# A change to a kernel

A Trainium2 kernel in raw Bass. Each change is traced through the code before it is run; then its result is given, and at the end why.

## The inputs

From the reference program:

~~~python
kernel_name = 'mk_gnn_ffn_d2_gnn_r16_b7a4e7'
~~~

The reference program's inputs, by name, type and shape:

~~~text
x: float32 [6250, 256]
src: int32 [100000]
dst: int32 [100000]
edge_attr_64: float32 [100000, 64]
L0_gnn_W_fc: float32 [256, 256]
L0_gnn_W_e: float32 [64, 256]
L0_gnn_attn_h: float32 [8, 32]
L0_gnn_attn_e: float32 [8, 32]
L0_gnn_attn_t: float32 [8, 32]
L0_gnn_bias: float32 [8, 32]
L0_ffn_sW1: float32 [256, 256]
L0_ffn_sb1: float32 [256]
L0_ffn_sW2: float32 [256, 128]
L0_ffn_sb2: float32 [128]
L0_ffn_sW3: float32 [128, 256]
L0_ffn_sb3: float32 [256]
L0_ffn_eW1: float32 [4, 256, 128]
L0_ffn_eb1: float32 [4, 128]
L0_ffn_eW2: float32 [4, 128, 64]
L0_ffn_eb2: float32 [4, 64]
L0_ffn_eW3: float32 [4, 64, 256]
L0_ffn_eb3: float32 [4, 256]
L0_ffn_gW: float32 [256, 4]
L0_ffn_gb: float32 [4]
L1_gnn_W_src: float32 [256, 256]
L1_gnn_gamma: float32 [256]
L1_gnn_beta: float32 [256]
L1_ffn_router_w: float32 [32, 256]
L1_ffn_router_b: float32 [32]
L1_ffn_W1: float32 [32, 256, 64]
L1_ffn_b1: float32 [32, 64]
L1_ffn_W2: float32 [32, 64, 256]
L1_ffn_b2: float32 [32, 256]
~~~

## The kernel

This version passes the check below. Parts that the changes do not touch are left out, as marked.

~~~python
from contextlib import ExitStack, contextmanager
import concourse.bass as bass
from concourse import mybir
fp32 = mybir.dt.float32
bf16 = mybir.dt.bfloat16
i32 = mybir.dt.int32
u32 = mybir.dt.uint32
ALU = mybir.AluOpType
ACT = mybir.ActivationFunctionType
AX = mybir.AxisListType
P = 125
N, E, D = 6250, 100000, 256
NT = N // P
EP = 128
ES = 784
EA = EP * ES
EF = E // ES
EL = E - EF * ES
KD = D // 128
# ... lines 20 to 24 left out
NR = N + 2 + EP
QB = 112
UT = 16
# ... lines 28 to 31 left out
LOW = -1.0e30
# ... lines 33 to 35 left out
ds = bass.ds
PARTS = (slice(0, 112), slice(112, P))
def hold(eng, sem, value, pace):
    eng.wait_ge(sem, value)
    eng.sem_inc(pace, 1)
# ... lines 41 to 54 left out
def program(nc, x, src, dst, edge_attr, W_fc, W_e, attn_h, attn_e, attn_t, bias, sW1, sb1, sW2, sb2, sW3, sb3,
            eW1, eb1, eW2, eb2, eW3, eb3, gW, gb, W_src, gamma, beta, router_w, router_b, W1, b1, W2, b2, out):
    ctx = ExitStack()
    def dram(name, shape, dt=fp32):
        return nc.dram_tensor(name, shape, dt, kind="Internal").ap()
    FT = dram("ft_rows", (N, D + H0))
    ETD = dram("et_rows", (N, H0))
    STARTD = dram("et_at_starts", (EA, H0))
    PRED = dram("score_parts", (EA, H0))
    CONTD = dram("edge_goes_on", (EA,))
    RANKD = dram("edge_rank", (EA,))
# ... lines 66 to 68 left out
    with ctx:
        def sb(stack, name, shape, dt=fp32):
            return stack.enter_context(nc.sbuf_tensor(name, shape, dt))
        def ps(stack, name, shape, dt=fp32):
            return stack.enter_context(nc.psum_tensor(name, shape, dt))
# ... lines 74 to 77 left out
        def gather_sem(name):
            return ctx.enter_context(nc.semaphore(name))
        @contextmanager
        def phase():
            with ExitStack() as stack:
                current.append((stack, []))
                yield
                with nc.Block() as block:
                    @block.sync
                    def _(sp):
                        for one in current[-1][1]:
                            sp.sem_clear(one)
# ... lines 90 to 92 left out
        sem.gather = lambda name, n=1: [gather_sem(f"{name}{k}") for k in range(n)]
        pace = {e: ctx.enter_context(nc.semaphore(f"pace_{e}")) for e in ("pe", "act", "dve", "pool", "sp")}
        MEAN = sb(ctx, "MEAN", [P, NT])
        RSTD = sb(ctx, "RSTD", [P, NT])
        ST = sb(ctx, "ST", [P, NT * 6])
        ident = sb(ctx, "ident", [128, 128])
        iota = sb(ctx, "iota", [128, 128])
        below = sb(ctx, "below", [128, 128])
        ones = sb(ctx, "ones", [1, 128])
        epsc = sb(ctx, "epsc", [128, 1])
        DEG = sb(ctx, "DEG", [P, NT])
        RDEG = sb(ctx, "RDEG", [P, NT])
        FIRSTI = sb(ctx, "FIRSTI", [P, NT], i32)
        RANKI = sb(ctx, "RANKI", [P, NT], i32)
# ... lines 107 to 112 stand in the diff
            X = sb(s, "X0", [P, NT * D])
            constants(nc, sem, ident, iota, below, ones, epsc)
# ... lines 115 to 124 stand in the diff
            add_attention(nc, sb, sem, sems, pace, x, RSUMD, RANKI, bias, X, ST)
            norm_stats(nc, sb, sem, "b", X, ST, MEAN, RSTD, epsc)
            gated_experts(nc, sb, ps, sem, sems, pace, sW1, sb1, sW2, sb2, sW3, sb3, eW1, eb1, eW2, eb2, eW3, eb3,
                          gW, gb, X, ST, MEAN, RSTD, ident, ones)
        with phase(), ExitStack() as s:
# ... lines 130 to 133 left out
            ACC = sb(s, "ACC1", [128, KD * NR])
            sum_segments(nc, sb, ps, sem, sems, pace, "b", XND, iota, SRCT, RELT, BASEI, ACC)
            rank_rows(nc, sb, ps, sem, sems, pace, "b", ident, W_src, ACC, RSUMD)
        M1 = sb(ctx, "M1", [128, KD, NE * EH])
        M2 = sb(ctx, "M2", [EH + 1, NE, D])
        with phase():
            mean_layer(nc, sb, ps, sem, sems, pace, RSUMD, RANKI, RDEG, gamma, beta, W1, W2, b2, M1, M2, X, ST, MEAN, RSTD,
                       ident, epsc)
        PAY = sb(ctx, "PAY", [P, NT, PW])
        POSI = sb(ctx, "POSI", [P, NT], i32)
        TE1 = sb(ctx, "TE1", [1, TL], i32)
        TE2 = sb(ctx, "TE2", [1, TL], i32)
        with phase():
            norm_stats(nc, sb, sem, "d", X, ST, MEAN, RSTD, epsc)
            route_tokens(nc, sb, ps, sem, sems, router_w, router_b, X, MEAN, RSTD, ident, iota, below, ones, PAY, POSI, TE1, TE2)
            expert_tiles(nc, sb, ps, sem, sems, SORTD, PAY, POSI, TE1, TE2, M1, b1, M2, ident, out)
def constants(nc, sem, ident, iota, below, ones, epsc):
    set0 = sem("const_set")
    with nc.Block() as block:
        @block.gpsimd
        def _(pool):
            nc.gpsimd.memset(ident[:, :], 0.0).then_inc(set0, 1)
# ... lines 156 to 165 left out
def norm_stats(nc, sb, sem, tag, X, ST, MEAN, RSTD, epsc, rows=False):
    stats_done, sd_done = sem(f"stats_done_{tag}"), sem(f"sd_done_{tag}")
    with ExitStack() as s:
        MV = sb(s, f"MV{tag}", [P, NT, 2])
        SD = sb(s, f"SD{tag}", [P, NT])
        with nc.Block() as block:
# ... lines 172 to 185 left out
            def _(act):
                act.wait_ge(stats_done, 1)
                nc.scalar.activation(SD[:, :], MV[:, :, 1], ACT.Sqrt, bias=epsc[0:P, :]).then_inc(sd_done, 1)
def row_stats(nc, ST, X, i):
    nc.vector.bn_stats(ST[:, ds(i * 6, 6)], X[:, ds(i * D, D)])
def embed_nodes(nc, sb, ps, sem, sems, pace, x, W_fc, attn_h, attn_t, X, ST, MEAN, RSTD, ident, epsc, FT, ETD):
    x_in, w_in = sem("x_in"), sem("w_in")
    with ExitStack() as s:
# ... lines 194 to 230 left out
        with nc.Block() as block:
# ... lines 232 to 241 left out
            def _(pe):
                pe.sem_inc(xn_free, 2)
# ... lines 244 to 249 left out
                def rest(g, k, more):
# ... lines 251 to 253 left out
                    pe.sem_inc(xn_free, 1)
# ... lines 255 to 263 left out
            def _(act):
                act.sem_inc(row_ready, 2)
                def copy(g, k):
                    hold(act, t_ready, g + 1, pace["act"])
                    nc.scalar.activation(xnT[k][:, :], pT[k][:, 0:GT * KD * P], ACT.Copy).then_inc(xT_ready, 1)
                def rest(g, k, more):
# ... lines 270 to 273 left out
                    nc.scalar.activation(row[k][:, 0, :], pF[k][0][0:P, 0:WX], ACT.Copy)
                    nc.scalar.activation(row[k][:, 1, :], pF[k][1][0:P, 0:WX], ACT.Copy).then_inc(row_ready, 1)
                alternate(act, NGR, copy, rest)
            @block.sync
            def _(sp):
                for k in range(2):
                    sp.sem_inc(stored[k], 32)
# ... lines 281 to 283 left out
                        sp.dma_start(to[:, ds(g * GT, GT), :], row[k][:, :, a:b]).then_inc(stored[k], 16)
                alternate(sp, NGR, lambda g, k: None, store)
# ... lines 286 to 292 stand in the diff
        V = sb(s, "V", [EP, ES * H0])
        F = sb(s, "F", [EP, ES * H0])
# ... lines 295 to 297 left out
        with ExitStack() as t:
            QI = sb(t, "QI", [QB, ES // QB, EP], i32)
            QF = sb(t, "QF", [QB, ES // QB, EP])
# ... lines 301 to 316 left out
            with nc.Block() as block:
                @block.sync
                def _(sp):
# ... lines 320 to 329 left out
                    sp.dma_start(DXI[1:EP, 0:1], dv[:, ES - 1:ES], allow_slow_non_contiguous=True).then_inc(ld, 16)
                    sp.dma_start(DXI[0:EF - 1, ES + 1:ES + 2], dv[1:EF, 0:1], allow_slow_non_contiguous=True).then_inc(ld, 16)
                    sp.dma_start(DXI[EF - 1:EF, ES + 1:ES + 2], dl[:, 0:1]).then_inc(ld, 16)
                    sp.dma_start(QI[:, 0:NB, :], src[0:NB * QB * EP].rearrange("(b q p) -> q b p", q=QB, p=EP)).then_inc(ld, 16)
# ... lines 334 to 338 left out
                    sp.dma_start(STARTD.rearrange("(p j) h -> p (j h)", j=ES), F[:, :]).then_inc(zero_in, 16)
                    sp.wait_ge(zero_in, 16)
                @block.vector
                def _(dve):
# ... lines 343 to 368 left out
                    for b in range(ES // QB):
                        dve.wait_ge(qt, b + 1)
                        nc.vector.tensor_copy(SRCT[:, b * QB:(b + 1) * QB], pQ[0:EP, 0:QB]).then_inc(qc, 1)
                @block.tensor
                def _(pe):
                    pe.wait_ge(prep, 2)
                    for b in range(ES // QB):
                        if b:
                            pe.wait_ge(qc, b)
                        nc.tensor.transpose(pQ[0:EP, 0:QB], QF[:, b, :], ident[0:QB, 0:QB]).then_inc(qt, 1)
# ... lines 379 to 381 left out
            hot, hot_free = sems("hot", 2), sems("hot_free", 2)
            ev = edge_attr[0:EF * ES, :].rearrange("(p j) d -> p (j d)", j=ES)
            el = edge_attr[EF * ES:E, :].rearrange("(o j) d -> o (j d)", o=1)
            with nc.Block() as block:
                @block.sync
                def _(sp):
                    for c in range(NCH):
# ... lines 389 to 394 left out
                        else:
                            sp.sem_inc(e_in[k], 16)
                @block.tensor
                def _(pe):
                    for k in range(2):
                        pe.sem_inc(e_free[k], 1)
                        pe.sem_inc(hot_free[k], 1)
                        pe.sem_inc(sc_free[k], 1)
                    nc.tensor.matmul(pH[0:P, 0:NT], ZB[:, 0:P], ZB[:, 0:NT], start=True, stop=False,
                                     skip_group_check=True)
                    def chunk(g, k):
# ... lines 406 to 417 left out
                        pe.sem_inc(e_free[k], 1)
# ... lines 419 to 430 left out
                def _(act):
                    def chunk(g, k):
                        hold(act, tr[k], g + 1, pace["act"])
                        nc.scalar.activation(eT[k][:, 0:4 * EP], pE[k][:, 0:4 * EP], ACT.Copy)
                        nc.scalar.activation(eT[k][:, 4 * EP:8 * EP], pX[k][:, 0:4 * EP], ACT.Copy).then_inc(cp[k], 1)
                        hold(act, sc[k], g + 1, pace["act"])
                        nc.scalar.activation(V[:, ds((g * 2 + k) * (C * H0), C * H0)], pS[k][:, 0:C * H0],
                                             ACT.Copy).then_inc(sc_free[k], 1)
# ... lines 439 to 443 left out
                def _(dve):
                    def chunk(g, k):
# ... lines 446 to 451 left out
                        last.then_inc(hot[k], 1)
# ... lines 453 to 461 left out
            with nc.Block() as block:
                @block.vector
                def _(dve):
# ... lines 465 to 481 left out
                    for n, to in enumerate((FIRSTI, RANKI)):
# ... lines 483 to 489 left out
        with ExitStack() as t:
# ... lines 491 to 494 left out
            C0 = sb(t, "C0", [EP, H0])
            OFF = sb(t, "OFF", [EP, 1])
# ... lines 497 to 502 stand in the diff
            in_, c0_in, v_done, out_ = sem("starts_in"), sem.gather("c0_in")[0], sem("parts_done"), sem("parts_out")
            c_done, rtot, rpre, rk_done = sem("cont_done"), sem("rank_totals"), sem("rank_prefix"), sem("ranks_done")
            rk_out, rq_in, rq_done, rt, rtc = (sem("ranks_out"), sem("ranks_in"), sem("ranks_rel"), sem("ranks_T"),
# ... lines 506 to 508 left out
            with nc.Block() as block:
                @block.gpsimd
                def _(pool):
                    pool.dma_start(ETS[:, :], ETD.rearrange("(p i) h -> p (i h)", i=NT)).then_inc(et_in, 16)
                    pool.wait_ge(et_in, 16)
                    for i in range(NT):
                        pool.indirect_dma_start(STARTD[:, :], bass.IndirectOffsetOnAxis(ap=FIRSTI[:, i:i + 1], axis=0),
                                                ETS[:, i * H0:(i + 1) * H0], None,
                                                bounds_check=EA - 1, oob_is_err=False).then_inc(st, 16)
                    pool.indirect_dma_start(C0[:, :], None, ETD[:, :],
                                            bass.IndirectOffsetOnAxis(ap=DXI[:, 1:2], axis=0)).then_inc(c0_in, 16)
                @block.sync
                def _(sp):
                    sp.wait_ge(c_done, 1)
                    sp.dma_start(CONTD.rearrange("(p j) -> p j", j=ES), CONT[:, :]).then_inc(out_, 16)
                    sp.wait_ge(rk_done, 1)
                    sp.dma_start(RANKD.rearrange("(p j) -> p j", j=ES), RK[:, :]).then_inc(rk_out, 16)
                    sp.wait_ge(rk_out, 16)
# ... lines 527 to 532 stand in the diff
                    sp.dma_start(PRED.rearrange("(p j) h -> p (j h)", j=ES), V[:, :]).then_inc(out_, 16)
                    sp.wait_ge(out_, 32)
                @block.tensor
                def _(pe):
                    pe.wait_ge(rtot, 1)
                    nc.tensor.matmul(pR[0][:, 0:1], below[:, :], TOTR[:, :], start=True, stop=True).then_inc(rpre, 1)
                    for b in range(ES // QB):
# ... lines 540 to 550 stand in the diff
                    nc.vector.tensor_tensor_scan(RK[:, :], ONE[:, :], RK[:, :], 0.0, ALU.mult, ALU.add)
                    dve.drain()
                    nc.vector.tensor_copy(TOTR[:, :], RK[:, ES - 1:ES]).then_inc(rtot, 1)
                    dve.wait_ge(rpre, 1)
# ... lines 555 to 561 stand in the diff
                    for b in range(ES // QB):
                        last = nc.vector.tensor_scalar(RQ[:, b, :], RQ[:, b, :], OFFQ[:, b:b + 1], None, ALU.subtract)
# ... lines 564 to 584 stand in the diff
        SC = sb(s, "SCT", [EP, H0, UT])
        CT = sb(s, "CTU", [128, EP + 1])
        PEN = sb(s, "PENU", [128, EP + 1])
# ... lines 588 to 594 left out
        Q = sb(s, "Qends", [128, 7, UT])
        QS = sb(s, "QS", [H0, 7 * UT])
        MR = sb(s, "MR", [H0, UT + 1])
# ... lines 598 to 605 stand in the diff
        BU1 = sb(s, "BU1", [128, 1])
        WP = sb(s, "WP", [H0, UT + 1])
        AL = [sb(s, f"AL{k}", [128, 2, KD, UT]) for k in range(SL)]
# ... lines 609 to 612 left out
        NBK = 4
        pA = [ps(s, f"apA{m}", [128, 512]) for m in range(NBK)]
        MQ, SQ, FQ, GQ, CQ, PQ, WQ = range(7)
        ld, sel, sel2 = sem("parts_in"), sem("sel_set"), sem("sel_T")
        with nc.Block() as block:
            @block.sync
            def _(sp):
                cv = CONTD.rearrange("(c m j) -> m c j", m=UT, j=EP)
# ... lines 621 to 624 left out
            def _(pool):
                for one in (HSEL, HSELT):
                    nc.gpsimd.memset(one[:, :], 1.0).then_inc(sel, 1)
# ... lines 628 to 630 left out
                for one, pat, base, mul in ((HSEL, [[-UT, H0]], 0, 1), (HSEL, [[UT, H0]], UT - 1, -1),
                                            (HSELT, [[1, 128]], 0, -UT), (HSELT, [[-1, 128]], UT - 1, UT)):
                    nc.gpsimd.affine_select(out=one[:, :], in_=one[:, :], compare_op=ALU.is_ge, fill=0.0,
# ... lines 634 to 641 left out
                nc.gpsimd.iota(BU[:, :], pattern=[[-1, UT]], base=0, channel_multiplier=1,
                               allow_small_or_imprecise_dtypes=True).then_inc(sel2, 1)
            @block.vector
            def _(dve):
                nc.vector.memset(CONTU[:, NCH * EP:NCH * EP + 1], 0.0)
                nc.vector.memset(ACC[:, :], 0.0)
# ... lines 648 to 654 stand in the diff
                nc.vector.memset(TR[:, :], 1.0)
                dve.wait_ge(sel2, 1)
                dve.drain()
                for h in range(H0):
                    nc.vector.scalar_tensor_tensor(MSEL[:, :], BU[:, :], float(h * UT), MSEL[:, :], ALU.is_equal, ALU.add)
                    dve.drain()
                nc.vector.tensor_copy(pL[0:EP, 256:256 + EP], iota[0:EP, 0:EP])
# ... lines 662 to 666 left out
        g_in, pre_in = sem.gather("arows", SL), sems("pre_in", SL)
# ... lines 668 to 673 left out
        hot, hot_free, w_ready = sem("ahot"), sem("ahot_free"), sem("aweighted")
        fc_ready, val_ready = sems("firsts_ready", 2), sems("firsts_done", 2)
        prod, pfree = sems("aprod", NBK), sems("abank_free", NBK)
# ... lines 677 to 681 left out
        with nc.Block() as block:
            @block.gpsimd
            def _(pool):
                for t in range(ES):
# ... lines 686 to 688 left out
                    pool.indirect_dma_start(G[c % SL][:, m, :], None, FT[:, :],
                                            bass.IndirectOffsetOnAxis(ap=SRCT[:, t:t + 1], axis=0)
                                            ).then_inc(g_in[c % SL], 16)
            @block.sync
            def _(sp):
                pv = PRED.rearrange("(t p) h -> p t h", p=EP)
                def load(c, k, i, more=True):
                    hold(sp, pre_free, c + 1, pace["sp"])
                    sp.dma_start(PRE[k][:, :, :], pv[:, ds(c * UT, UT), :]).then_inc(pre_in[k], 16)
                sp.sem_inc(pre_free, SL)
                rotate(sp, NCH, SL, lambda c, k, i: None, load)
            @block.scalar
            def _(act):
                regs = [[act.alloc_register(f"abase{h}_{m}") for m in range(HT)] for h in range(2)]
                acc = ACC[:, :].rearrange("p (c r) -> p c r", c=KD)
                def penalties(c):
                    nc.scalar.activation(CT[:, :], CONTU[:, ds(c * EP, EP + 1)], ACT.Copy)
                    nc.scalar.activation(PEN[:, :], CONTU[:, ds(c * EP, EP + 1)], ACT.Identity, bias=LOWC[:, :],
                                         scale=-LOW).then_inc(pen_ready, 1)
# ... lines 708 to 713 left out
                def first(c, k, i):
                    act.sem_inc(fc_ready[1], 1)
# ... lines 716 to 718 left out
                def finish(h, n):
                    hold(act, val_ready[h], n, pace["act"])
                    for j in range(HT):
                        r = act.snap(regs[h][j], min_val=0, max_val=N + 1)
                        nc.scalar.activation(acc[:, :, ds(r, 1)], VAL[h][:, :, j:j + 1], ACT.Copy)
                def rest(c, k, i, more):
                    steps = {3: exponentials, 9: chain}
                    for h in range(2):
                        act.load(regs[h], BASEI[0:1, ds(c * UT + h * HT, HT)])
                        for j in range(HT):
                            m = h * HT + j
                            if more and m in steps:
                                steps[m](c + 1)
# ... lines 732 to 742 stand in the diff
                            finish(1, c + 1)
                    if not (isinstance(c, int) and c + 2 >= NCH):
                        penalties(c + 2)
                    finish(0, c + 1)
                act.load(regs[1], BASEI[0:1, 0:HT])
                rotate(act, NCH, SL, first, rest)
                finish(1, NCH + 1)
            @block.tensor
            def _(pe):
                pe.sem_inc(g_free, SL * WG)
                pe.sem_inc(hot_free, SL)
                for b in range(NBK):
                    pe.sem_inc(pfree[b], 1)
                def scores(c):
                    hold(pe, e_ready, c + 1, pace["pe"])
                    nc.tensor.transpose(pU[:, 0:EP], SC[:, :, :].rearrange("p h m -> p (h m)"),
                                        ident[0:EP, 0:EP]).then_inc(u_ready, 1)
# ... lines 760 to 763 left out
                def own_shares(c):
                    hold(pe, s_ready, c + 1, pace["pe"])
                    nc.tensor.matmul(pQ[:, 128:128 + UT], HSELT[:, :], R["be"][:, :], start=True, stop=True).then_inc(bu_ready, 1)
# ... lines 767 to 772 left out
                def attention(c):
                    hold(pe, a_ready, c + 1, pace["pe"])
                    nc.tensor.transpose(pV[0:EP, 0:128], U["a"][:, :], ident[:, :]).then_inc(at_ready, 1)
# ... lines 776 to 778 left out
                def rest(c, k, i, more):
                    steps = {0: scores, 8: ends}
                    hold(pe, hot, c * 2 + 2, pace["pe"])
                    for m in range(UT):
                        if more and m in steps:
                            steps[m](c + 1)
                        b = m % NBK
                        if m % WB == 0:
# ... lines 787 to 793 stand in the diff
                            hold(pe, prod[b], c * CPB + m // NBK + 1, pace["pe"])
                            pe.sem_inc(g_free, 1)
                    pe.sem_inc(hot_free, 1)
# ... lines 797 to 800 left out
                rotate(pe, NCH, SL, first, rest)
            @block.vector
            def _(dve):
                def scores(c, k, i):
                    hold(dve, g_in[k], i * (16 * UT) + 16 * UT, pace["dve"])
                    hold(dve, pre_in[k], i * 16 + 16, pace["dve"])
                    nc.vector.tensor_tensor(SC[:, :, :].rearrange("p h m -> p m h"), G[k][:, :, D:RW], PRE[k][:, :, :], ALU.add)
                    dve.drain()
                    dve.sem_inc(pre_free, 1)
                    nc.vector.scalar_tensor_tensor(SC[:, :, :], SC[:, :, :], SLOPE, SC[:, :, :], ALU.mult,
                                                   ALU.max).then_inc(e_ready, 1)
# ... lines 812 to 818 stand in the diff
                def maxima(c):
                    hold(dve, u_ready, c + 1, pace["dve"])
# ... lines 821 to 829 left out
                def sums(c):
# ... lines 831 to 864 left out
                def joint_shares(c):
# ... lines 866 to 868 left out
                    nc.vector.tensor_tensor(R["sb"][:, :], ends_of(GQ), XA[:, 1, :], ALU.mult)
# ... lines 870 to 884 left out
                    nc.vector.tensor_tensor(R["an"][:, :], R["tn"][:, :], R["sn"][:, :], ALU.mult).then_inc(s_ready, 1)
# ... lines 886 to 894 left out
                def weight(c, k, n):
# ... lines 896 to 898 left out
                    v = G[k][:, m:m + WB, 0:D].rearrange("p m (h d) -> p m h d", d=HD)
                    nc.vector.tensor_tensor(v, v, pV[0:EP, 0:128].rearrange("p (h m) -> p h m", m=UT)[:, :, m:m + WB].rearrange("p h m -> p m h").unsqueeze(3)
                                            .to_broadcast([EP, WB, H0, HD]), ALU.mult).then_inc(w_ready, 1)
                def shares_before(c, k):
                    hold(dve, su_ready, c + 1, pace["dve"])
                    nc.vector.tensor_copy(AL[k][:, :, :, :],
                                          pL[:, 0:2 * KD * UT].rearrange("p (n f m) -> p n f m", f=KD, m=UT))
# ... lines 906 to 914 stand in the diff
                                                            VAL[1 - h][:, f, HT - 1:HT], ALU.mult, ALU.add)
                    last.then_inc(val_ready[h], 1)
                def first(c, k, i):
# ... lines 918 to 920 left out
                    sums(c)
# ... lines 922 to 925 left out
                def rest(c, k, i, more):
# ... lines 927 to 936 left out
                    firsts(c + 1, (k - 1) % SL, 1)
                    if more:
                        sums(n)
# ... lines 940 to 947 left out
                        attention(n)
                rotate(dve, NCH, SL, first, rest)
# ... lines 950 to 999 stand in the diff
                    dve.sem_inc(pfree[m], 1)
                nc.vector.memset(ACC[:, :], 0.0)
# ... lines 1002 to 1018 stand in the diff
        col = [sb(s, f"col{tag}{k}", [128, KD * P]) for k in range(K)]
        row = [sb(s, f"rrow{tag}{k}", [P, D]) for k in range(K)]
# ... lines 1021 to 1025 left out
        with nc.Block() as block:
            @block.scalar
            def _(act):
                v = ACC[:, :].rearrange("p (c r) -> p c r", c=KD)
                for k in range(K):
                    act.sem_inc(t_ready[k], 1)
                with act.Fori(0, NT // K) as g:
                    for k in range(K):
                        hold(act, t_ready[k], g + 1, pace["act"])
                        nc.scalar.activation(col[k][:, :].rearrange("p (c r) -> p c r", c=KD),
                                             v[:, :, ds((g * K + k) * P, P)], ACT.Copy).then_inc(c_ready[k], 1)
# ... lines 1037 to 1053 left out
            def _(dve):
                for k in range(K):
                    dve.sem_inc(r_ready[k], 1)
# ... lines 1057 to 1062 left out
            def _(sp):
                if weight is not None:
                    sp.dma_start(W[:, :, :], weight.rearrange("(k p) n -> p k n", p=128)).then_inc(w_in, 16)
                for k in range(K):
                    sp.sem_inc(r_out[k], 16)
# ... lines 1068 to 1073 left out
def add_attention(nc, sb, sem, sems, pace, x, RSUMD, RANKI, bias, X, ST):
    K = 5
    b_in = sem("bias_in")
    with ExitStack() as s:
# ... lines 1078 to 1080 left out
        y_in, y_free, idx_ready = sem.gather("y_in", 2), sems("y_free", 2), sems("yidx_ready", 2)
        with nc.Block() as block:
            @block.sync
            def _(sp):
# ... lines 1085 to 1087 left out
                sp.dma_start(BI[:, :], bias.rearrange("h d -> (h d)").partition_broadcast(P)).then_inc(b_in, 16)
                sp.wait_ge(b_in, 48)
            @block.gpsimd
            def _(pool):
                with pool.Fori(0, NT // (2 * K)) as g:
                    for k in range(2):
                        hold(pool, y_free[k], g + 1, pace["pool"])
                        nc.gpsimd.memset(Y[k][:, :], 0.0).then_inc(idx_ready[k], 1)
                        nc.gpsimd.tensor_copy(idx[k][:, :], RANKI[:, ds((g * 2 + k) * K, K)]).then_inc(idx_ready[k], 1)
                        hold(pool, idx_ready[k], g * 2 + 2, pace["pool"])
                        for m in range(K):
                            pool.indirect_dma_start(Y[k][:, m * D:(m + 1) * D], None, RSUMD[:, :],
                                                    bass.IndirectOffsetOnAxis(ap=idx[k][:, m:m + 1], axis=0),
                                                    bounds_check=N - 1, oob_is_err=False).then_inc(y_in[k], 16)
            @block.vector
            def _(dve):
                for k in range(2):
                    dve.sem_inc(y_free[k], 1)
                dve.wait_ge(b_in, 48)
                with dve.Fori(0, NT // (2 * K)) as g:
                    for k in range(2):
# ... lines 1109 to 1116 left out
                        dve.sem_inc(y_free[k], 1)
                        for m in range(K):
                            row_stats(nc, ST, X, (g * 2 + k) * K + m)
def store_normed(nc, sb, sem, sems, pace, X, MEAN, RSTD, XND):
    K = 5
    with ExitStack() as s:
# ... lines 1123 to 1125 left out
        with nc.Block() as block:
# ... lines 1127 to 1136 left out
            def _(sp):
                for k in range(2):
                    sp.sem_inc(n_out[k], 32)
# ... lines 1140 to 1146 left out
def gated_experts(nc, sb, ps, sem, sems, pace, sW1, sb1, sW2, sb2, sW3, sb3, eW1, eb1, eW2, eb2, eW3, eb3, gW, gb,
                  X, ST, MEAN, RSTD, ident, ones):
    NB = NG * EH2 // 128
    with ExitStack() as s:
# ... lines 1151 to 1187 left out
        NM = KD + 1 + NG + NB
        bank = [n % 3 for n in range(NM)]
        per = [bank.count(b) for b in range(3)]
        with nc.Block() as block:
            @block.sync
            def _(sp):
# ... lines 1194 to 1213 left out
                for to, of in loads:
                    sp.dma_start(to, of, allow_slow_non_contiguous=True).then_inc(w_in, 16)
# ... lines 1216 to 1227 left out
        with nc.Block() as block:
# ... lines 1229 to 1307 left out
            def _(act):
                def normed(g, k):
                    hold(act, t_ready, g + 1, pace["act"])
                    nc.scalar.activation(xT[k][:, :, :].rearrange("p c (k q) -> p k c q", q=P),
                                         pT[:, 0:GT * KD * P].rearrange("p (k c q) -> p k c q", c=KD, q=P),
                                         ACT.Copy).then_inc(x_ready, 1)
# ... lines 1314 to 1322 left out
                def rest(g, k, more):
                    def mid(n, to, b):
                        hold(act, m_ready[bank[n]], g * per[bank[n]] + n // 3 + 1, pace["act"])
                        nc.scalar.activation(to, pM[bank[n]][:, 0:GC], ACT.Relu, bias=b).then_inc(m_read[bank[n]], 1)
# ... lines 1327 to 1338 left out
                    act.sem_inc(e2_ready, 1)
# ... lines 1340 to 1343 left out
            def _(pe):
                for b in range(3):
                    pe.sem_inc(m_read[b], 1)
                for m in range(GT):
                    pe.sem_inc(o_read[m], 1)
                pe.sem_inc(l_read, 1)
                pe.sem_inc(wt_copied, 1)
# ... lines 1351 to 1413 left out
def mean_layer(nc, sb, ps, sem, sems, pace, RSUMD, RANKI, RDEG, gamma, beta, W1, W2, b2, M1, M2, X, ST, MEAN,
               RSTD, ident, epsc):
    K = 5
    with ExitStack() as s:
# ... lines 1418 to 1422 left out
        SC = sb(s, "SC", [128, KD])
        SH = sb(s, "SH", [128, KD])
# ... lines 1425 to 1522 left out
        with nc.Block() as block:
            @block.scalar
            def _(act):
                for m in range(K):
                    act.sem_inc(zt_ready[m], 1)
                with act.Fori(0, NT // K) as g:
                    for m in range(K):
                        hold(act, zt_ready[m], g + 1, pace["act"])
                        for c in range(KD):
                            last = nc.scalar.activation(zr[m][:, c, :], Z[:, c, ds((g * K + m) * P, P)], ACT.Relu,
                                                        bias=SH[:, c:c + 1], scale=SC[:, c:c + 1])
# ... lines 1534 to 1568 left out
def route_tokens(nc, sb, ps, sem, sems, router_w, router_b, X, MEAN, RSTD, ident, iota, below, ones, PAY, POSI, TE1, TE2):
    NGR = NT // GT
    with ExitStack() as s:
# ... lines 1572 to 1595 left out
        w_in, rt, rw_ready, id_set = sem("rw_in"), sem("router_T"), sem("router_Tcopied"), sem("ids_set")
# ... lines 1597 to 1743 left out
def expert_tiles(nc, sb, ps, sem, sems, SORTD, PAY, POSI, TE1, TE2, M1, b1, M2, ident, out):
    S = 4
    TS = 16
    RG = 16
    with ExitStack() as s:
# ... lines 1749 to 1758 left out
        pR = [ps(s, f"spR{k}", [128, 512]) for k in range(2)]
# ... lines 1760 to 1767 left out
        with nc.Block() as block:
# ... lines 1769 to 1853 left out
            def _(dve):
                for k in range(2):
                    nc.vector.memset(hT[k][EH:EH + 1, :], 1.0).then_inc(one_set, 1)
                regs = [dve.alloc_register(f"tb1_{m}") for m in range(RG)]
# ... lines 1858 to 1908 left out
~~~

## The check

Each version is built for the chip and then run in the instruction-level simulator with its race detector on. The run must end, and the outputs must be finite and agree with the reference within bounds. A version can fail by a data race, a semaphore race, a deadlock, NaN or inf, wrong values, a read of memory that it has not written, or a refusal by the build. The simulator fills memory that was never written with NaN and refuses most reads of bytes that still belong to an earlier tile. The race detector takes semaphore waits and drains, with what follows from them, as order. Queue order serves between TensorE's matmuls and transposes, except in the row-tile case below; on another engine it does not order a compute instruction's write after an earlier compute instruction's read, whatever the distance. It also counts as data races, when nothing orders them, two engines on one PSUM bank and 32-partition quadrant, reads included; two matmuls from different row tiles of one tiling mode into one bank and quadrant; and two Pool instructions in which different Q7 cores both read or both write the same 16 partitions, the cores being counted from each operand's start partition. A wait on an engine's compute instruction covers its earlier compute instructions. Most reads of SBUF or PSUM bytes last written under another tensor's name are refused, padding included.

## Change 1, to the kernel above

~~~diff
--- before.py
+++ after.py
@@ -107,6 +107,7 @@
         SRCT = sb(ctx, "SRCT", [EP, ES], i32)
         RELT = sb(ctx, "RELT", [EP, ES])
         BASEI = sb(ctx, "BASEI", [1, ES], i32)
+        GOES = sb(ctx, "GOES", [EP, ES])
         def xt(i):
             return X[:, ds(i * D, D)]
         with phase(), ExitStack() as s:
@@ -115,10 +116,10 @@
             embed_nodes(nc, sb, ps, sem, sems, pace, x, W_fc, attn_h, attn_t, X, ST, MEAN, RSTD, ident, epsc, FT, ETD)
         with phase():
             prepare_edges(nc, sb, ps, sem, sems, pace, src, dst, edge_attr, W_e, attn_e, ident, iota, below,
-                          ETD, STARTD, PRED, CONTD, RANKD, DEG, RDEG, FIRSTI, RANKI, SRCT, RELT, BASEI)
+                          ETD, STARTD, PRED, CONTD, RANKD, DEG, RDEG, FIRSTI, RANKI, SRCT, RELT, GOES, BASEI)
         with phase(), ExitStack() as s:
             ACC = sb(s, "ACC0", [128, KD * NR])
-            attend(nc, sb, ps, sem, sems, pace, FT, PRED, CONTD, ident, iota, SRCT, RELT, BASEI, ACC)
+            attend(nc, sb, ps, sem, sems, pace, FT, PRED, CONTD, ident, iota, SRCT, RELT, GOES, BASEI, ACC)
             rank_rows(nc, sb, ps, sem, sems, pace, "a", ident, None, ACC, RSUMD)
         X = sb(ctx, "X", [P, NT * D])
         with phase():
@@ -286,7 +287,7 @@
                 for k in range(2):
                     sp.wait_ge(stored[k], 32 * ((NGR + 1 - k) // 2 + 1))
 def prepare_edges(nc, sb, ps, sem, sems, pace, src, dst, edge_attr, W_e, attn_e, ident, iota, below,
-                  ETD, STARTD, PRED, CONTD, RANKD, DEG, RDEG, FIRSTI, RANKI, SRCT, RELT, BASEI):
+                  ETD, STARTD, PRED, CONTD, RANKD, DEG, RDEG, FIRSTI, RANKI, SRCT, RELT, GOES, BASEI):
     C = 16
     NCH = ES // C
     with ExitStack() as s:
@@ -497,6 +498,8 @@
             TOTR = sb(t, "TOTR", [EP, 1])
             RQ = sb(t, "RQ", [QB, ES // QB, EP])
             OFFQ = sb(t, "OFFQ", [QB, ES // QB])
+            NEXQ = sb(t, "NEXQ", [QB, ES // QB])
+            GQ = sb(t, "GQ", [QB, ES // QB, EP])
             BASEF = sb(t, "BASEF", [1, ES])
             pR = [ps(t, f"pR{k}", [128, 512]) for k in range(2)]
             et_in, st = sem.gather("et_loaded")[0], sem.gather("starts")[0]
@@ -527,6 +530,10 @@
                     sp.dma_start(RQ[:, :, :], RANKD.rearrange("(b q p) -> q b p", q=QB, p=EP)).then_inc(rq_in, 16)
                     sp.dma_start(BASEF[:, :], RANKD.rearrange("(o t p) -> o t p", o=1, p=EP)[:, :, 0],
                                  allow_slow_non_contiguous=True).then_inc(rq_in, 16)
+                    rv = RANKD.rearrange("(b q p) -> q b p", q=QB, p=EP)
+                    sp.dma_start(NEXQ[0:QB - 1, :], rv[1:QB, :, 0], allow_slow_non_contiguous=True).then_inc(rq_in, 16)
+                    sp.dma_start(NEXQ[QB - 1:QB, 0:ES // QB - 1], rv[0:1, 1:ES // QB, 0],
+                                 allow_slow_non_contiguous=True).then_inc(rq_in, 16)
                     sp.wait_ge(st, 16 * NT)
                     sp.dma_start(F[:, :], STARTD.rearrange("(p j) h -> p (j h)", j=ES)).then_inc(in_, 16)
                     sp.wait_ge(v_done, 1)
@@ -540,11 +547,13 @@
                         pe.wait_ge(rq_done, 1)
                         if b >= 2:
                             pe.wait_ge(rtc, b - 1)
-                        nc.tensor.transpose(pR[b % 2][:, 0:QB], RQ[:, b, :], ident[0:QB, 0:QB]).then_inc(rt, 1)
+                        nc.tensor.transpose(pR[b % 2][:, 0:QB], RQ[:, b, :], ident[0:QB, 0:QB])
+                        nc.tensor.transpose(pR[b % 2][:, 128:128 + QB], GQ[:, b, :], ident[0:QB, 0:QB]).then_inc(rt, 1)
                 @block.vector
                 def _(dve):
                     nc.vector.tensor_tensor(CONT[:, :], DX[:, 1:ES + 1], DX[:, 0:ES], ALU.is_equal).then_inc(c_done, 1)
                     nc.vector.memset(ONE[:, :], 1.0)
+                    nc.vector.memset(NEXQ[:, :], -1.0)
                     dve.drain()
                     nc.vector.tensor_scalar(RK[:, :], CONT[:, :], -1.0, 1.0, ALU.mult, ALU.add)
                     dve.drain()
@@ -555,7 +564,9 @@
                     nc.vector.tensor_scalar(OFF[:, :], pR[0][:, 0:1], 1.0, None, ALU.subtract)
                     dve.drain()
                     nc.vector.tensor_scalar(RK[:, :], RK[:, :], OFF[:, :], None, ALU.add).then_inc(rk_done, 1)
-                    dve.wait_ge(rq_in, 32)
+                    dve.wait_ge(rq_in, 64)
+                    for b in range(ES // QB):
+                        nc.vector.tensor_scalar(GQ[:, b, :], RQ[:, b, :], NEXQ[:, b:b + 1], None, ALU.is_equal)
                     nc.vector.tensor_copy(BASEI[:, :], BASEF[:, :])
                     nc.vector.tensor_copy(OFFQ[:, :], RQ[:, :, 0])
                     dve.drain()
@@ -564,21 +575,23 @@
                     last.then_inc(rq_done, 1)
                     for b in range(ES // QB):
                         dve.wait_ge(rt, b + 1)
-                        nc.vector.tensor_copy(RELT[:, b * QB:(b + 1) * QB], pR[b % 2][:, 0:QB]).then_inc(rtc, 1)
+                        nc.vector.tensor_copy(RELT[:, b * QB:(b + 1) * QB], pR[b % 2][:, 0:QB])
+                        nc.vector.tensor_copy(GOES[:, b * QB:(b + 1) * QB], pR[b % 2][:, 128:128 + QB]).then_inc(rtc, 1)
                     dve.wait_ge(in_, 16)
                     dve.wait_ge(c0_in, 16)
                     for h in range(H0):
                         nc.vector.tensor_tensor_scan(head(F, h), CONT[:, :], head(F, h), C0[:, h:h + 1], ALU.mult, ALU.add)
                     dve.drain()
                     nc.vector.tensor_tensor(V[:, :], V[:, :], F[:, :], ALU.add).then_inc(v_done, 1)
-def attend(nc, sb, ps, sem, sems, pace, FT, PRED, CONTD, ident, iota, SRCT, RELT, BASEI, ACC):
+def attend(nc, sb, ps, sem, sems, pace, FT, PRED, CONTD, ident, iota, SRCT, RELT, GOES, BASEI, ACC):
     NCH = ES // UT
     SL = 3
     HT = UT // 2
     RW = D + H0
     with ExitStack() as s:
         G = [sb(s, f"G{k}", [EP, UT, RW]) for k in range(SL)]
-        HOT = [sb(s, f"AHOT{k}", [EP, UT, EP]) for k in range(SL)]
+        HW = EP + 1
+        HOT = [sb(s, f"AHOT{k}", [EP, UT, HW]) for k in range(SL)]
         PRE = [sb(s, f"PRE{k}", [EP, UT, H0]) for k in range(SL)]
         CONTU = sb(s, "CONTU", [128, NCH * EP + 1])
         LOWC = sb(s, "LOWC", [128, 1])
@@ -598,8 +611,11 @@
         TR = sb(s, "TR", [H0, UT + 1])
         XA = sb(s, "XA", [H0, 3, UT])
         R = {n: sb(s, f"R_{n}", [H0, UT]) for n in ("pc", "mn", "d0", "d1", "ta", "tw", "tn", "sb", "sn", "be", "aw", "an")}
-        FC = [sb(s, f"FC{h}", [128, KD, HT]) for h in range(2)]
-        LC = [sb(s, f"LC{h}", [128, KD, HT]) for h in range(2)]
+        FL = sb(s, "FL", [128, KD, 2 * HT + SL * UT])
+        def first_at(h):
+            return h * HT
+        def carry_at(k, h):
+            return 2 * HT + k * UT + h * HT
         VAL = [sb(s, f"VAL{h}", [128, KD, HT]) for h in range(2)]
         FT1 = [sb(s, f"FT1{h}", [128, KD, HT]) for h in range(2)]
         BU = sb(s, "BU", [128, UT])
@@ -648,7 +664,7 @@
                 nc.vector.memset(MSEL[:, :], 0.0)
                 nc.vector.memset(LOWC[:, :], LOW)
                 nc.vector.memset(WP[:, :], 0.0)
-                for one in (FC[1], LC[1], VAL[0]):
+                for one in (FL, VAL[0]):
                     nc.vector.memset(one[:, :, :], 0.0)
                 nc.vector.memset(AL[SL - 1][:, :, :, :], 0.0)
                 nc.vector.memset(MR[:, :], LOW)
@@ -732,11 +748,12 @@
                             b = m % NBK
                             hold(act, prod[b], c * CPB + m // NBK + 1, pace["act"])
                             r = act.snap(regs[h][j], min_val=0, max_val=N + 1)
-                            sums = pA[b][:, 0:2 * EP].rearrange("p (c r) -> p c r", c=KD)
+                            sums = pA[b][:, 0:KD * HW].rearrange("p (c r) -> p c r", c=KD)
+                            f = first_at(h) + j
+                            n = carry_at(k, h) + j + 1 if m < UT - 1 else carry_at((k + 1) % SL, 0)
                             act.drain()
-                            nc.scalar.activation(LC[h][:, :, j:j + 1], acc[:, :, ds(r, 1)], ACT.Copy)
-                            nc.scalar.activation(FC[h][:, :, j:j + 1], sums[:, :, 0:1], ACT.Copy)
-                            nc.scalar.activation(acc[:, :, ds(r + 1, EP - 1)], sums[:, :, 1:EP], ACT.Copy).then_inc(pfree[b], 1)
+                            nc.scalar.activation(acc[:, :, ds(r + 1, EP - 1)], sums[:, :, 1:EP], ACT.Copy)
+                            nc.scalar.activation(FL[:, :, f:n + 1:n - f], sums[:, :, 0:HW:EP], ACT.Copy).then_inc(pfree[b], 1)
                         hold(act, pfree[NBK - 1], c * CPB + (h + 1) * (CPB // 2) + 1, pace["act"])
                         act.sem_inc(fc_ready[h], 1)
                         if h == 0:
@@ -787,7 +804,7 @@
                             hold(pe, w_ready, c * WG + m // WB + 1, pace["pe"])
                         hold(pe, pfree[b], c * CPB + m // NBK + 1, pace["pe"])
                         for f in range(KD):
-                            last = nc.tensor.matmul(pA[b][:, f * EP:(f + 1) * EP], G[k][:, m, f * 128:(f + 1) * 128],
+                            last = nc.tensor.matmul(pA[b][:, f * HW:(f + 1) * HW], G[k][:, m, f * 128:(f + 1) * 128],
                                                     HOT[k][:, m, :], start=True, stop=True)
                         last.then_inc(prod[b], 1)
                         if m % WB == WB - 1:
@@ -812,7 +829,8 @@
                 def onehots(c, k, h):
                     if h == 0:
                         dve.wait_ge(hot_free, c + 1)
-                    nc.vector.tensor_tensor(HOT[k][:, h * HT:(h + 1) * HT, :],
+                        nc.vector.tensor_copy(HOT[k][:, :, EP], GOES[:, ds(c * UT, UT)])
+                    nc.vector.tensor_tensor(HOT[k][:, h * HT:(h + 1) * HT, 0:EP],
                                             pL[0:EP, 256:256 + EP].unsqueeze(1).to_broadcast([EP, HT, EP]),
                                             RELT[:, ds(c * UT + h * HT, HT)].unsqueeze(2).to_broadcast([EP, HT, EP]),
                                             ALU.is_equal).then_inc(hot, 1)
@@ -906,9 +924,9 @@
                 def firsts(n, k, h):
                     a = slice(h * HT, (h + 1) * HT)
                     dve.wait_ge(fc_ready[h], n)
-                    nc.vector.tensor_tensor(FT1[h][:, :, :], LC[h][:, :, :], AL[k][:, 1, :, a], ALU.mult)
-                    dve.drain()
-                    nc.vector.tensor_tensor(FT1[h][:, :, :], FT1[h][:, :, :], FC[h][:, :, :], ALU.add)
+                    nc.vector.tensor_tensor(FT1[h][:, :, :], FL[:, :, carry_at(k, h):carry_at(k, h) + HT], AL[k][:, 1, :, a], ALU.mult)
+                    dve.drain()
+                    nc.vector.tensor_tensor(FT1[h][:, :, :], FT1[h][:, :, :], FL[:, :, first_at(h):first_at(h) + HT], ALU.add)
                     dve.drain()
                     for f in range(KD):
                         last = nc.vector.tensor_tensor_scan(VAL[h][:, f, :], AL[k][:, 0, f, a], FT1[h][:, f, :],
@@ -950,50 +968,68 @@
                 firsts(NCH + 1, (NCH - 1) % SL, 1)
 def sum_segments(nc, sb, ps, sem, sems, pace, tag, TABLE, iota, SRCT, RELT, BASEI, ACC):
     K = 8
+    R = 4
+    NG8 = ES // K
     with ExitStack() as s:
-        G = [[sb(s, f"G{tag}{k}_{m}", [EP, D]) for m in range(K)] for k in range(2)]
+        G = [[sb(s, f"G{tag}{k}_{m}", [EP, D]) for m in range(K)] for k in range(R)]
         HOT = [sb(s, f"HOT{tag}{k}", [EP, K, EP]) for k in range(2)]
         OFF = [sb(s, f"OFF{tag}{k}", [EP, K, EP]) for k in range(2)]
         NREL = [sb(s, f"NREL{tag}{k}", [EP, K]) for k in range(2)]
         pA = [ps(s, f"pA{tag}{m}", [128, 512]) for m in range(K)]
-        g_in = [sem.gather(f"rows_in_{tag}{k}", K) for k in range(2)]
+        g_in = [sem.gather(f"rows_in_{tag}{k}", K) for k in range(R)]
         hot, prod = sems(f"onehot_{tag}", 2), sems(f"prod_{tag}", K)
         pfree = sems(f"sum_bank_free_{tag}", K)
+        def bank(k, m):
+            return k % 2 * (K // 2) + m // 2
+        def last_bank(k):
+            return bank(k, K - 1)
+        def groups(eng, body):
+            with eng.Fori(0, NG8 // R) as g:
+                for k in range(R):
+                    body(g, g * R + k, k)
+            for k in range(NG8 % R):
+                body(NG8 // R, NG8 // R * R + k, k)
         with nc.Block() as block:
             @block.gpsimd
             def _(pool):
                 for t in range(ES):
                     g, m = divmod(t, K)
-                    if m == 0 and g >= 2:
-                        pool.wait_ge(prod[K - 1], g + 1)
-                    pool.indirect_dma_start(G[g % 2][m][:, :], None, TABLE[:, :],
+                    if m == 0 and g >= R:
+                        pool.wait_ge(prod[last_bank(g)], g // R * 2 + g % R // 2)
+                    pool.indirect_dma_start(G[g % R][m][:, :], None, TABLE[:, :],
                                             bass.IndirectOffsetOnAxis(ap=SRCT[:, t:t + 1], axis=0)
-                                            ).then_inc(g_in[g % 2][m], 16)
+                                            ).then_inc(g_in[g % R][m], 16)
             @block.tensor
             def _(pe):
-                pe.sem_inc(prod[K - 1], 2)
-                with pe.Fori(0, ES // (2 * K)) as g:
-                    for k in range(2):
-                        hold(pe, hot[k], g + 1, pace["pe"])
-                        for m in range(K):
-                            hold(pe, g_in[k][m], g * 16 + 16, pace["pe"])
-                            pe.wait_ge(pfree[m], g * 2 + k + 1)
-                            for c in range(KD):
-                                last = nc.tensor.matmul(pA[m][:, c * EP:(c + 1) * EP], G[k][m][:, c * 128:(c + 1) * 128],
-                                                        HOT[k][:, m, :], start=True, stop=True)
-                            last.then_inc(prod[m], 1)
+                for k in range(2):
+                    pe.sem_inc(prod[last_bank(k)], 1)
+                def group(r, g, k):
+                    hold(pe, hot[k % 2], r * 2 + k // 2 + 1, pace["pe"])
+                    for m in range(K):
+                        hold(pe, g_in[k][m], r * 16 + 16, pace["pe"])
+                        b = bank(k, m)
+                        if m % 2 == 0:
+                            pe.wait_ge(pfree[b], r * 2 + k // 2 + 1)
+                        for c in range(KD):
+                            o = m % 2 * KD * EP + c * EP
+                            last = nc.tensor.matmul(pA[b][:, o:o + EP], G[k][m][:, c * 128:(c + 1) * 128],
+                                                    HOT[k % 2][:, m, :], start=True, stop=True)
+                        if m % 2:
+                            last.then_inc(prod[b], 1)
+                groups(pe, group)
             @block.scalar
             def _(act):
-                with act.Fori(0, ES // (2 * K)) as g:
-                    for k in range(2):
-                        nc.scalar.activation(NREL[k][:, :], RELT[:, ds((g * 2 + k) * K, K)], ACT.Copy, scale=-1.0)
-                        act.drain()
-                        for m in range(K):
-                            nc.scalar.activation(OFF[k][:, m, :], iota[0:EP, 0:EP], ACT.Abs, bias=NREL[k][:, m:m + 1])
-                        act.drain()
-                        act.wait_ge(prod[K - 1], g * 2 + k + 1)
-                        nc.scalar.activation(HOT[k][:, :, :], OFF[k][:, :, :], ACT.Relu, bias=1.0,
-                                             scale=-1.0).then_inc(hot[k], 1)
+                def group(r, g, k):
+                    k2 = k % 2
+                    nc.scalar.activation(NREL[k2][:, :], RELT[:, ds(g * K, K)], ACT.Copy, scale=-1.0)
+                    act.drain()
+                    for m in range(K):
+                        nc.scalar.activation(OFF[k2][:, m, :], iota[0:EP, 0:EP], ACT.Abs, bias=NREL[k2][:, m:m + 1])
+                    act.drain()
+                    act.wait_ge(prod[last_bank(k)], r * 2 + k // 2 + 1)
+                    nc.scalar.activation(HOT[k2][:, :, :], OFF[k2][:, :, :], ACT.Relu, bias=1.0,
+                                         scale=-1.0).then_inc(hot[k2], 1)
+                groups(act, group)
             @block.vector
             def _(dve):
                 for m in range(K):
@@ -1002,17 +1038,20 @@
                 dve.drain()
                 regs = [dve.alloc_register(f"base_{tag}{m}") for m in range(K)]
                 acc = ACC[:, :].rearrange("p (c r) -> p c r", c=KD)
-                with dve.Fori(0, ES // (2 * K)) as g:
-                    for k in range(2):
-                        t = (g * 2 + k) * K
-                        dve.load(regs, BASEI[0:1, ds(t, K)])
-                        for m in range(K):
-                            r = dve.snap(regs[m], min_val=0, max_val=N + 1)
-                            dve.wait_ge(prod[m], g * 2 + k + (3 if m == K - 1 else 1))
-                            nc.vector.tensor_tensor(acc[:, :, ds(r, EP)], acc[:, :, ds(r, EP)],
-                                                    pA[m][:, 0:2 * EP].rearrange("p (c r) -> p c r", c=KD),
-                                                    ALU.add).then_inc(pfree[m], 1)
-                            dve.drain()
+                def group(r, g, k):
+                    dve.load(regs, BASEI[0:1, ds(g * K, K)])
+                    for m in range(K):
+                        b = dve.snap(regs[m], min_val=0, max_val=N + 1)
+                        q = bank(k, m)
+                        if m % 2 == 0:
+                            dve.wait_ge(prod[q], r * 2 + k // 2 + (2 if q == last_bank(k) else 1))
+                        o = m % 2 * KD * EP
+                        last = nc.vector.tensor_tensor(acc[:, :, ds(b, EP)], acc[:, :, ds(b, EP)],
+                                                       pA[q][:, o:o + KD * EP].rearrange("p (c r) -> p c r", c=KD), ALU.add)
+                        if m % 2:
+                            last.then_inc(pfree[q], 1)
+                        dve.drain()
+                groups(dve, group)
 def rank_rows(nc, sb, ps, sem, sems, pace, tag, ident, weight, ACC, RSUMD):
     K = 5
     with ExitStack() as s:
~~~

### Trace

**Step 1. Hunks in order.**
- `GOES` [128, 784] fp32 is allocated on `ctx` and passed to `prepare_edges` and `attend`.
- `prepare_edges` gains `NEXQ` [112, 7] and `GQ` [112, 7, 128].
- SP issues two more DMAs into `NEXQ` on `rq_in`.
- PE adds a second transpose into `pR[b % 2][:, 128:240]`, which now carries `rt`.
- DVE gains `memset(NEXQ, -1.0)`, `wait_ge(rq_in, 64)`, seven `is_equal` into `GQ`, and a `GOES` copy that now carries `rtc`.
- `attend`: `HOT` widens to `HW` = 129; `FL` [128, 2, 64] replaces `FC` and `LC` and is zeroed.
- ACT drops the `LC` read of `acc` and writes two `FL` columns in one strided copy, which carries `pfree[b]`.
- PE writes 129 columns per `f`; `onehots` fills `HOT[k][:, :, EP]`; `firsts` reads `FL`.
- `sum_segments`: four `G` slots, two tiles per bank, a `Fori` plus a tail, new counts on `prod`, `pfree`, `hot`, `g_in`.

**Step 2. Writers of `NEXQ`.** The first DMA fills partitions 0..110, columns 0..6. The second fills partition 111, columns 0..5. Element [111, 6] comes only from the memset. Is the memset before the DMAs? It stands ahead of `dve.drain()`, later DVE work ends in `then_inc(rk_done, 1)`, and SP passes `sp.wait_ge(rk_done, 1)` before issuing them. Four DMAs give 64, matching `wait_ge(rq_in, 64)`. Every byte is written, in order.

**Step 3. `GQ`, `pR`, `GOES`.** The `is_equal` ops read `RQ` and the in-place subtract rewrites it; the `dve.drain()` after the `OFFQ` copy separates them. PE waits `rq_done`, which sits on a later DVE instruction and so covers `GQ`. Both transposes are fp32 inside one 512-column bank. `rt` is on the second, `rtc` on the second copy. At b = 2 PE waits `rtc` ≥ 1, both reads of bank 0 from b = 0; at b = 6 it waits 5, the copies of b = 4. `GQ[q, b, p]` is 1 where the edge's rank equals the first rank of the next tile; the last tile compares with -1 and gets 0.

**Step 4. Shapes in `attend`.** The two matmuls fill columns 0..128 and 129..257, 258 ≤ 512, each a single group with `start=True, stop=True`. `sums[:, :, 0:HW:EP]` picks columns 0 and 128. For k = 0, m = 0: f = 0, n = 17, slice `0:18:17`, two columns. For k = 2, m = 15: f = 15, n = `carry_at(0, 0)` = 16, step 1. For k = 1, m = 15: n = 48, step 33. For m = 7, n = `carry_at(k, 0)` + 8 = `carry_at(k, 1)`. The largest n is 63 (k = 2, m = 14), inside 64. The printed `SL - 1` slot uses treat k as a Python integer.

**Step 5. `HOT` column 128.** The copy follows `wait_ge(hot_free, c + 1)`. The `hot` increment sits on the later `tensor_tensor`, which writes columns 0..127, disjoint bytes. PE's `hold(pe, hot, c * 2 + 2)` covers the copy.

**Step 6. Carry values.** Column 128 is the weighted sum of tile t's edges whose segment continues into t+1. The old `LC` read `acc[r]`, which held the previous tile's partial for that rank, or 0 for a new rank. One case needs care: a tile wholly inside one segment. The old tile then wrote only zeros at r+1 onward, and `LC` read an older value. The new carry equals that tile's own first sum, which the scan through `VAL` may also carry. Whether `AL[k][:, 1]` masks it is decided in left-out lines. With 100000 edges over 6250 nodes, 16 per node on average, a real segment of over 128 edges is unlikely; the 352 padding edges are the exposed case, and their rows lie in the spare part of `NR`.

**Step 7. ACT neighbours.** Tile m writes `acc[r+1 .. r+127]`, overlapping tile m−1's range; `act.drain()` remains before each tile. The two activations inside a tile write different tensors. `pfree[b]` is on the last PSUM reader and covers the earlier one.

**Step 8. `FL`, read after write.** `fc_ready[h]` follows `hold(act, pfree[3], c*CPB + (h+1)*(CPB//2) + 1)`, with CPB = 4 from PE's counts. For c = 0, h = 0 that is 3: the initial 1 plus m = 3 and m = 7. Half 0 reads firsts 0..7 and carries 0..7 of slot k; carry 0 came from m = 15 of chunk c−1, or the memset at c = 0. Half 1 reads carry 8 (from m = 7) through 15 (from m = 14). The priming call reads slot 2, columns 56..63, zeroed.

**Step 9. `FL`, write after read.** The order rests on `finish`, which holds `val_ready[h]` after the scan. `finish(0, c + 1)` ends chunk c, so firsts 0..7 are read before chunk c+1 rewrites them. `finish(1, c + 1)` runs after half 0 of chunk c and awaits the read of chunk c−1's half 1, before firsts 8..15 are rewritten. Can a half-0 write meet that pending read? It reads firsts 8..15 and slot k−1 carries 8..15, while ACT writes firsts 0..7 and slot k carries 1..8: disjoint. During half 1, DVE reads slot k carries 0..7 while ACT writes carries 9..15 and slot k+1 carry 0, last read at chunk c−2. No shared element appears.

**Step 10. `sum_segments` counts.** NG8 = 98 = 24·4 + 2, so the tail runs k = 0, 1 with r = 24 and g = 96, 97. Even groups use banks 0..3, odd groups 4..7; `last_bank` is 3 or 7. The parity index is r·2 + k//2 = g//2 = j.
- `prod[3]` starts at 1 and is i + 2 after same-parity group i.
- Pool at g = 4 reuses the slot of g = 0 and waits 1·2 + 0 = 2. At g = 6 it waits 3 (g = 2 done); at g = 97 it waits 48, j = 46, group 93. All exact.
- ACT rewrites `HOT[k2]` after `prod` ≥ j + 1, group j−1 done; j = 0 passes on the initial 1.
- PE waits `pfree[b]` ≥ j + 1, initial 1 plus DVE's increment on the odd tile, which follows a drain of the even one.
- DVE waits `prod` ≥ j + 1, or j + 2 on the last bank; the increment follows both tiles, so PE has left the bank.
- `g_in[k][m]` needs r·16 + 16: 400 in the tail, the 25th gather of slots 0 and 1.

Can a waited value be overshot? PE reaches `prod` of group j+1 only after `hot`, which follows ACT's wait, and after `pfree`, which follows DVE's. Pool's wait for group g−4 precedes the gathers of group g, but group g−2 can raise the same `prod` first, since its gathers are already issued. The increments come from one engine in order, and each value has one producer; the old code had pool waiting on `prod[K - 1]` for group g−2, now it waits for group g−4. This is the least closed point.

**Step 11. Space.** `sum_segments`: `ACC` 2·6380·4 = 51040, `G` 32768, `HOT` and `OFF` 16384, `X` 51200, persistent under 16 KiB: about 167 KB. `attend` grows by about 3.5 KB. In `prepare_edges` the growth is 3136 + 3584 + 28 bytes; its total cannot be formed, as `H0` and several tiles are left out. PSUM use is unchanged.

**Step 12. Weighing.** No fault is certain on the printed lines. The residual risks, in order met: space in `prepare_edges`, the carry for whole-segment tiles, and the lagging pool wait. The riskiest new access is ACT's strided write into `FL` beside DVE's reads, closed by `hold(act, val_ready[h], n, pace["act"])` and the three rotating carry slots. The version is expected to pass.

Verdict before the run: it passes the check (chance of passing: 66 in 100).

### Result

The version passed the check. It also gave the right result on a Trainium2 chip.

## Why change 1 passed

A near version failed with a data race:

~~~text
PsumBankConflict: PSUM bank conflict (core 0): DVE READ(pAb0) and the earlier PE WRITE(pAb0) both use PSUM bank 0, partitions 0-31, and nothing orders them: the earlier instruction is PE instruction #4822 and engine DVE is only synchronized with PE instructions through #4806.
Prior Instruction I-12899 :  PE Matmult out=[dt.float32@pAb0_set+384:[[512, 128], [1, 128]]] in=[dt.float32@HOTb1_set:[[1024, 128], [1, 128]], dt.float32@Gb1_0_set+128:[[256, 128], [1, 128]]] start_tensor_calc=True stop_tensor_calc=True tile_size=(128, 128) tile_position=(0, 0)  update:S[prod_b0]++1
[cut]
~~~

From that version to this one (the hunks that bear on the fault; 2 others are left out):

~~~diff
--- before.py
+++ after.py
@@ -980,4 +980,8 @@
         hot, prod = sems(f"onehot_{tag}", 2), sems(f"prod_{tag}", K)
         pfree = sems(f"sum_bank_free_{tag}", K)
+        def bank(k, m):
+            return k % 2 * (K // 2) + m // 2
+        def last_bank(k):
+            return bank(k, K - 1)
         def groups(eng, body):
             with eng.Fori(0, NG8 // R) as g:
@@ -998,15 +1002,19 @@
             @block.tensor
             def _(pe):
-                pe.sem_inc(prod[K - 1], 2)
+                for k in range(2):
+                    pe.sem_inc(prod[last_bank(k)], 1)
                 def group(r, g, k):
                     hold(pe, hot[k % 2], r * 2 + k // 2 + 1, pace["pe"])
                     for m in range(K):
                         hold(pe, g_in[k][m], r * 16 + 16, pace["pe"])
-                        pe.wait_ge(pfree[m], g + 1)
+                        b = bank(k, m)
+                        if m % 2 == 0:
+                            pe.wait_ge(pfree[b], r * 2 + k // 2 + 1)
                         for c in range(KD):
-                            o = (k % 2) * KD * EP + c * EP
-                            last = nc.tensor.matmul(pA[m][:, o:o + EP], G[k][m][:, c * 128:(c + 1) * 128],
+                            o = m % 2 * KD * EP + c * EP
+                            last = nc.tensor.matmul(pA[b][:, o:o + EP], G[k][m][:, c * 128:(c + 1) * 128],
                                                     HOT[k % 2][:, m, :], start=True, stop=True)
-                        last.then_inc(prod[m], 1)
+                        if m % 2:
+                            last.then_inc(prod[b], 1)
                 groups(pe, group)
             @block.scalar
@@ -1026,5 +1034,5 @@
             def _(dve):
                 for m in range(K):
-                    dve.sem_inc(pfree[m], 2)
+                    dve.sem_inc(pfree[m], 1)
                 nc.vector.memset(ACC[:, :], 0.0)
                 dve.drain()
@@ -1035,9 +1043,12 @@
                     for m in range(K):
                         b = dve.snap(regs[m], min_val=0, max_val=N + 1)
-                        dve.wait_ge(prod[m], g + (3 if m == K - 1 else 1))
-                        o = (k % 2) * KD * EP
-                        nc.vector.tensor_tensor(acc[:, :, ds(b, EP)], acc[:, :, ds(b, EP)],
-                                                pA[m][:, o:o + KD * EP].rearrange("p (c r) -> p c r", c=KD),
-                                                ALU.add).then_inc(pfree[m], 1)
+                        q = bank(k, m)
+                        if m % 2 == 0:
+                            dve.wait_ge(prod[q], r * 2 + k // 2 + (2 if q == last_bank(k) else 1))
+                        o = m % 2 * KD * EP
+                        last = nc.vector.tensor_tensor(acc[:, :, ds(b, EP)], acc[:, :, ds(b, EP)],
+                                                       pA[q][:, o:o + KD * EP].rearrange("p (c r) -> p c r", c=KD), ALU.add)
+                        if m % 2:
+                            last.then_inc(pfree[q], 1)
                         dve.drain()
                 groups(dve, group)
~~~

The most fragile place was `sum_segments`, where two tiles now share one 512-column PSUM bank. The Trainium skill's page "PSUM — Partial Sum Buffer" states that two engines on one bank and quadrant collide even at disjoint columns, and the check counts it the same way.

The near version split each bank `pA[m]` by group parity, `o = (k % 2) * KD * EP + c * EP`, and started `pfree[m]` at 2. PE's `pe.wait_ge(pfree[m], g + 1)` therefore passed for g = 1 with no DVE increment. The message names that write: `pAb0_set+384` (256 + 128, so c = 1) from `HOTb1` and `Gb1_0`, against a DVE read of `pAb0`, likely group 0's columns 0..255.

This version gives each parity its own banks: `return k % 2 * (K // 2) + m // 2`, 0..3 for even groups and 4..7 for odd. Both halves of a bank belong to one group. Apart from the initial 1 on banks 3 and 7, for which DVE waits one count more, `prod[b]` rises only under `if m % 2:`, after the second tile's last matmul, so DVE enters once PE has left. `pfree` starts at 1 and rises on DVE's second read, so `pe.wait_ge(pfree[b], r * 2 + k // 2 + 1)` holds PE out until both reads finish. The near version on a chip: not run.

The trace in hindsight. Step 10 decided it: its `prod` and `pfree` counts recount correctly and show PE and DVE never in one bank together. One number in step 11 is false: "persistent under 16 KiB". `M1` and `M2` are allocated later, but `SRCT`, `RELT`, `BASEI` and `GOES` take 12544 bytes, `ST` 1200, the six [P, NT] tiles 1200, `ident`, `iota`, `below` and `ones` 2048, `epsc` 4: 16996 bytes. The step's total becomes 168388 bytes, about 168 KB rather than 167. The fit is unaffected. Step 6 rested on left-out lines and a guess about padding edges; steps 8 and 9 inferred `CPB` and partly hidden call order. The pass settles the space in `prepare_edges`, the lagging pool wait under the detector, and the carry for these inputs only.

To carry over. When two matmul results are packed into one PSUM bank and share one increment and one free count, check that the producer's increment follows the last write to the whole bank and that the free count, initial value included, keeps PE out until every read of that bank is done. Disjoint columns give no protection.
